# A change to a kernel

A Trainium2 kernel in raw Bass. Each change is traced through the code before it is run; then its result is given, and at the end why.

## The inputs

From the reference program:

~~~python
kernel_name = 'mk_recurrent_d2_jaxref_r8_bc4d9f'
~~~

The reference program's inputs, by name, type and shape:

~~~text
L0_attn_x: float32 [16, 256, 128]
L0_attn_gamma: float32 [128]
L0_attn_w_q: float32 [128, 1024]
L0_attn_w_kv: float32 [128, 2048]
L0_attn_null_kv: float32 [16, 4, 64]
L0_attn_q_scale: float32 [64]
L0_attn_k_scale: float32 [64]
L0_attn_w_out: float32 [1024, 128]
L0_ffn_gate_W: float32 [128, 8]
L0_ffn_gate_b: float32 [8]
L0_ffn_W1: float32 [8, 128, 512]
L0_ffn_b1: float32 [8, 512]
L0_ffn_W2: float32 [8, 512, 128]
L0_ffn_b2: float32 [8, 128]
L1_attn_Wq: float32 [128, 128]
L1_attn_Wk: float32 [128, 128]
L1_attn_Wv: float32 [128, 128]
L1_attn_Wfc: float32 [128, 128]
L1_attn_bfc: float32 [128]
L1_attn_gamma: float32 [128]
L1_attn_beta: float32 [128]
L1_ffn_Wg: float32 [128, 8]
L1_ffn_W1: float32 [8, 128, 512]
L1_ffn_b1: float32 [8, 512]
L1_ffn_W2: float32 [8, 512, 128]
L1_ffn_b2: float32 [8, 128]
~~~

## The kernel

This version passes the check below. Parts that the changes do not touch are left out, as marked.

~~~python
import concourse.bass as bass
from concourse import mybir
from contextlib import ExitStack
F32, I32 = mybir.dt.float32, mybir.dt.int32
ACT, ALU, AX = mybir.ActivationFunctionType, mybir.AluOpType, mybir.AxisListType
NB, N, D = 16, 256, 128
P = 128
T = NB * N
NT = T // P
H, DH = 16, 64
HC = H // 2
NNULL = 2
E, DFF = 8, 512
FC = DFF // P
BLK = 256
# ... lines 16 to 27 left out
ROW = D + 1
# ... lines 29 to 34 left out
NPAIR = H // 2
NU, NQ = 12, 8
# ... lines 37 to 45 left out
def ring_uses(g, part, more):
    return [u for u in RING_USES[g][part] if u[2] <= more]
def step_uses(b, g, part):
    more = min(2, NB - 1 - b) if isinstance(b, int) else 2
    extra = {(1, 1): "xt", (3, 1): "lg"}.get((g, part)) if isinstance(b, int) and b >= FB + 3 else None
# ... lines 51 to 58 stand in the diff
for _b in range(NB):
    for _u in step_order(_b):
        RING_AT[_b, _u] = RING_START + len(RING_AT)
RING_ALL = RING_START + len(RING_AT)
UNITS = [(0, 0), (0, 1), (0, 2), (0, 3), (1, 0), (1, 1), (1, 2), (1, 3), (0, 4), (0, 5), (1, 4), (1, 5)]
def block_kernel(nc, a):
# ... lines 65 to 70 left out
    with ctx:
# ... lines 72 to 75 left out
        bank = [ctx.enter_context(nc.psum_tensor(f"bank{i}", [P, 512], F32)) for i in range(8)]
        RING, SBANK, TBANK, MISC, OB = bank[0:2], bank[2:4], bank[4:6], bank[6], bank[7]
        const = sb("const", [P, C_END])
        ident, tri = const[:, C_ID:C_ID + P], const[:, C_TRI:C_TRI + P]
        nbias = const[:, C_NB:C_NB + 64]
        mask1 = const[:, C_M1:C_M1 + 256]
        ones = sb("ones", [P, P])
        fill = sb("fill", [P, FILL])
        pidx = sb("pidx", [P, 1])
        XN = sb("XN", [P, NT, ROW])
        RA = sb("RA", [P, NT * D])
        RS_ = sb("RS_", [P, NT, D])
        small = sb("small", [P, 640])
        qscale, gamma0, gamma1, beta1 = (small[:, i:i + 1] for i in range(4))
        kscale = small[:, 4:5]
        gateb = small[:, 8:16]
        wn = small[:, 16:48]
        bfc = small[:, 48:176]
        MV = small[:, 176:240].rearrange("p (n s) -> p n s", s=2)
        VE, RSTD, T1, T2 = (small[:, 240 + 32 * i:272 + 32 * i] for i in range(4))
        G1W, G2W = small[:, 368:400], small[:, 400:432]
        ST6 = small[:, 432:624].rearrange("p (n s) -> p n s", s=6)
        gw1, gw0 = small[:, 624:632], small[:, 632:640]
# ... lines 99 to 101 left out
        arena = sb("arena", [P, ARENA])
# ... lines 103 to 111 left out
        kT = take(2 * HC * N).rearrange("p (i c n) -> p i c n", i=2, c=HC)
        alibi = take(H * N).rearrange("p (h n) -> p h n", h=H)
        wqkv = take(3 * H * DH)
        Vt = take(2 * 2 * H * DH).rearrange("p (i t n) -> p i t n", i=2, t=2)
        OT0 = take(NPAIR * N).rearrange("p (c n) -> p c n", c=NPAIR)
        OT1 = take(NPAIR * N).rearrange("p (c n) -> p c n", c=NPAIR)
        OT = (OT0, OT1)
        wo0 = take(HC * D).rearrange("p (c n) -> p c n", c=HC)
        nvT = take(HC * 2 * H).rearrange("p (c n) -> p c n", c=HC)
        nvw = take(D, 2 * H)
        SPb = take(2 * 768).rearrange("p (i n) -> p i n", i=2)
        PTb = take(2 * 768).rearrange("p (i n) -> p i n", i=2)
        rB = take(NPAIR * N).rearrange("p (c n) -> p c n", c=NPAIR)
        xa = take(2 * N).rearrange("p (i n) -> p i n", i=2)
# ... lines 126 to 129 left out
        nkT = take(2 * H)
# ... lines 131 to 139 left out
        cT = take(N, 48)
# ... lines 141 to 147 stand in the diff
        at[0] = 0
# ... lines 149 to 171 left out
        GA = arena[:, 4096 + 1024 + 1600:4096 + 1024 + 1600 + 2 * NT * D].rearrange("p (k t n) -> p k t n", k=2, t=NT)
# ... lines 173 to 181 left out
        FFN0 = ffn_buffers(XNf[:, 0:SIZES[0]], spare[:, 0:SIZES[1]], spare[:, SIZES[1]:SIZES[1] + SIZES[2]],
                           RSf[:, 1536:1536 + SIZES[3]], RSf[:, 1536 + SIZES[3]:1536 + SIZES[3] + SIZES[4]],
                           RA[:, 0:SIZES[5]], RA[:, SIZES[5]:SIZES[5] + SIZES[6]])
        at[0] = 4096 + 1024 + 1600 + 2 * NT * D
# ... lines 186 to 194 stand in the diff
            "sn_full", "s_full", "scores_seen", "ttr_done", "sn_step", "exp_done", "nsub_done", "pn_done", "den_step", "pt_full",
            "pt_evac", "comb_ready", "comb_seen", "sp_seen", "comb_full", "comb_evac", "recip_out", "recip_in", "o_full", "o_evac", "o_scaled",
            "y_full", "y_evac",
            *[f"rows_in{q}" for q in range(NBUF)], *[f"w_in{q}" for q in range(NBUF)], "xT_full", "xT_evac", "h_full", "gelu_done",
# ... lines 199 to 202 left out
        class Chain:
            def __init__(self, eng, s):
                self.eng, self.s, self.n = eng, s, 0
            def __call__(self, ins):
                ins.then_inc(self.s, 1)
# ... lines 208 to 223 left out
        def rsqrt(eng, link, out, x, t1, t2, seed=True, rounds=3):
# ... lines 225 to 249 left out
        def norm_twice(v, link, src, i0, n):
            for i in range(i0, i0 + n):
                ins = v.bn_stats(ST6[:, i], src[:, i])
            link(ins)
            for i in range(i0, i0 + n):
                ins = v.bn_aggr(MV[:, i], ST6[:, i])
            link(ins)
            s = slice(i0, i0 + n)
            v.tensor_scalar(VE2[:, 0, s], MV[:, s, 1], EPS, None, ALU.add)
            link(v.tensor_scalar(VE2[:, 1, s], MV[:, s, 1], 1.0 + EPS, EPS * EPS, ALU.mult, ALU.add))
            rsqrt(v, link, RSTD2[:, :, s], VE2[:, :, s], T3[:, :, s], T4[:, :, s])
            v.scalar_tensor_tensor(out=NMR2[:, :, s], in0=MV[:, s, 0].unsqueeze(1).to_broadcast([P, 2, n]), scalar=-1.0,
                                   in1=RSTD2[:, :, s], op0=ALU.mult, op1=ALU.mult).then_inc(S["stats_ready"], 1)
        def first_norm(act, i0, n, stats):
            act.wait_ge(S["stats_ready"], stats)
            for i in range(i0, i0 + n):
                act.activation(XN[:, i, 0:D], RS_[:, i], ACT.Identity, bias=NMR2[:, 0, i:i + 1], scale=RSTD2[:, 0, i:i + 1])\
                   .then_inc(S["xn_ready"], 1)
        def second_norm(v, i0, n, stats):
            v.wait_ge(S["stats_ready"], stats)
            for i in range(i0, i0 + n):
                v.tensor_scalar(XN2[:, i], RS_[:, i], MV[:, i, 0:1], RSTD2[:, 1, i:i + 1], ALU.subtract, ALU.mult)\
                 .then_inc(S["xn2_ready"], 1)
# ... lines 273 to 277 left out
        te = lambda x: x.rearrange("p (t e) -> p t e", e=E)
        et = lambda x: x.rearrange("p (e t) -> p e t", e=E)
        cc = lambda lo, n: const[:, lo:lo + n]
        def masks(v, link, mem, M1):
            LG, EQ, TOT, INC, MX, KM, PZ, CNT, CMP = mem
            w8 = cc(C_W8, E).unsqueeze(1).to_broadcast([P, NT, E])
            up = lambda x: x.unsqueeze(2).to_broadcast([P, NT, E])
            link(v.tensor_reduce(MX, te(LG), AX.X, ALU.max))
            link(v.tensor_tensor(te(EQ), te(LG), up(MX), ALU.is_equal))
            link(v.tensor_tensor(te(EQ), te(EQ), w8, ALU.mult))
            link(v.tensor_reduce(KM, te(EQ), AX.X, ALU.max))
            v.tensor_tensor(te(M1), te(EQ), up(KM), ALU.is_equal).then_inc(S["mask_ready"], 1)
        def totals(v, mem, keep, before, total):
            TOT = mem[2]
            v.wait_ge(S["rank_full"], 1)
            v.tensor_copy(keep, before[:, 0:256])
            v.tensor_copy(et(TOT), te(total[:, 0:256]).rearrange("p t e -> p e t")).then_inc(S["rank_evac"], 1)
            v.wait_ge(S["rank_evac"], 1)
# ... lines 296 to 326 left out
            v.tensor_copy(slots[:, 0, :], KM).then_inc(S["slots_ready"], 1)
# ... lines 328 to 355 left out
            v.tensor_copy(RUN, ranked[:, 2 * E * n:2 * E * (n + 1)]).then_inc(S["rank_evac"], 1)
            link(v.tensor_reduce(VAL[:, t0:t0 + n].rearrange("p t k -> p (t k)"), te(EQ2[:, 0:2 * E * n]), AX.X, ALU.add))
            v.tensor_copy(slots[:, 0, t0:t0 + n], VAL[:, t0:t0 + n, 0])
            v.tensor_scalar(slots[:, 1, t0:t0 + n], VAL[:, t0:t0 + n, 1], -1.0, None, ALU.mult).then_inc(S["slots_ready"], 1)
# ... lines 360 to 416 left out
        def ffn_sync(sp, layer, nblk, base, scattered, first_rows=None):
# ... lines 418 to 427 left out
            def step(j, q):
                sp.wait_ge(S["xT_evac"], j + (base + 1))
                load_rows(j + NBUF, q)
                sp.wait_ge(S["ye_evac"], j + (base + 1))
                load_weights(j + NBUF, q)
# ... lines 433 to 467 left out
        def ffn_tensor(pe, layer, nblk, base, counts):
            XT, HB, YB = bank[0:2], bank[2:6], bank[6:8]
# ... lines 470 to 492 left out
            def step(j, q, i, more=2):
                if more >= 2:
                    turn(j + 2, (q + 2) % NBUF, i + (q + 2) // NBUF)
                if more >= 1:
                    up(j + 1, (q + 1) % NBUF, i + (q + 1) // NBUF)
                down(j, q)
# ... lines 499 to 507 left out
        def ffn_scalar(act, layer, nblk, base, counts):
            HB = bank[2:6]
# ... lines 510 to 535 left out
        def ffn_vector(v, layer, nblk, base, counts):
            XT, YB = bank[0:2], bank[6:8]
# ... lines 538 to 544 left out
            def add_b2(j, q, i):
                v.wait_ge(S["ye_full"], j + (base + 1))
                v.wait_ge(S[f"w_in{q}"], (i + (counts[q] + 1)) * 32)
                v.tensor_tensor(yb[:, q, :].rearrange("p (t d) -> p t d", t=2),
                                YB[q % 2][:, 0:2 * D].rearrange("p (t d) -> p t d", t=2),
                                b2b[:, q].unsqueeze(1).to_broadcast([P, 2, D]), ALU.add).then_inc(S["ye_evac"], 1)
# ... lines 551 to 554 left out
            def step(j, q, i, more=True):
                if not layer and not (isinstance(j, int) and j == 0):
                    silu2(j - 1, (q + NBUF - 1) % NBUF)
                if more:
                    evac_x(j + 2, (q + 2) % NBUF, i + (q + 2) // NBUF)
                add_b2(j, q, i)
# ... lines 561 to 566 left out
            for j in range(m, nblk):
                step(j, j % NBUF, j // NBUF, more=j + 2 < nblk)
            if not layer:
                silu2(nblk - 1, (nblk - 1) % NBUF)
# ... lines 571 to 580 stand in the diff
        first_tile = lambda m: 2 * SETS[m][0]
        set_tiles = lambda m: slice(2 * SETS[m][0], 2 * SETS[m][-1] + 2)
# ... lines 583 to 587 left out
        def _(sp):
            def load_x(h):
                s = slice(*XPART[h:h + 2])
                sp.dma_start(RS_[:, s], x_v[:, s]).then_inc(S[f"x_in{h}"], 16)
# ... lines 592 to 599 stand in the diff
                sp.dma_start(kscale[64 * h:64 * h + 64], a["L0_attn_k_scale"].unsqueeze(1)).then_inc(S["scales_in"], 16)
# ... lines 601 to 610 stand in the diff
            sp.dma_start(xe[1][NOROWS:NOROWS + BLK, :].rearrange("(p r) d -> p (r d)", p=P), fill[:, :]).then_inc(S["filled"], 16)
            def fill_part(i):
# ... lines 613 to 615 left out
                sp.dma_start(flat[i * n:i * n + 16 * k].rearrange("(p r) d -> p r d", p=16),
                             fill[0:16, :].unsqueeze(1).to_broadcast([16, k, FILL])).then_inc(S["filled"], 16)
            def load_xa(b, p):
                sp.dma_start(xa[:, p], RA[:, RB(b)]).then_inc(S[f"xa_in{p}"], 16)
            def next_xa(b, p):
                sp.wait_ge(S["sn_full"], b + 2)
                sp.wait_ge(S["ring_full"], ring_use(b, ("unit", NU - 1, 1)) + 1)
                load_xa(b + 3, 1 - p)
            def spread(b):
# ... lines 625 to 627 left out
                sp.dma_start(rdd, cT[2 * H:3 * H, :]).then_inc(S["recip_out"], 16)
# ... lines 629 to 685 left out
        def _(pool):
# ... lines 687 to 691 left out
            pool.memset(c15, 1.5).then_inc(S["c15_ready"], 1)
            pool.wait_ge(S["c15_ready"], 2)
            def squares(a_, use, slots=range(NQ)):
                for i in slots:
                    t, k = UNITS[i]
                    pool.wait_ge(S["ring_evac"], use(i) + 1)
                    if i >= 2:
                        pool.wait_ge(S["ss_done"], a_ * NQ + (i - 1))
                    r = raw[:, t, 512 * k:512 * k + 512]
                    pool.tensor_tensor(sq[:, i % 2], r, r, ALU.mult).then_inc(S["sq_done"], 1)
            def normalise(a_):
# ... lines 703 to 708 left out
                        pool.tensor_tensor(out, i0, i1, op).then_inc(S["newton"], 1)
                        n += 1
                        pool.wait_ge(S["newton"], a_ * 12 + n)
                for t in range(2):
                    for k in range(4):
                        pool.tensor_tensor(raw[:, t, 512 * k:512 * k + 512].rearrange("p (h d) -> p h d", d=DH),
# ... lines 715 to 720 stand in the diff
            def scale_out(b, p):
# ... lines 722 to 726 left out
            def residual0(m, k):
                t = set_tiles(m)
                if k == 0:
                    pool.wait_ge(S[f"x1_in{m % 2}"], (m // 2 + 1) * 32)
                    pool.wait_ge(S["y_evac"], 2 * SETS[m][-1] + 2)
                    ins = pool.tensor_tensor(RS_[:, t], RS_[:, t], XN[:, t, 0:D], ALU.mult)
                else:
                    pool.wait_ge(S["gated"], 2 * m + 1)
                    ins = pool.tensor_tensor(xr[:, t], xr[:, t], RS_[:, t], ALU.add)
                ins.then_inc(S["gated"], 1)
            def norm_root(m):
# ... lines 738 to 740 left out
                pool.tensor_scalar(T1[:, s], MV[:, s, 0], -1.0, None, ALU.mult).then_inc(S["root_step"], 1)
# ... lines 742 to 758 left out
            def step(b, tiles=(), normalised=False, group=None, choice=0):
                p = b % 2
                tiles = list(tiles)
                if b + 1 < NB and not normalised:
                    normalise(b + 1)
                if b + 2 < NB:
                    squares(b + 2, lambda i: ring_use(b, ("unit", i, 2)), range(2))
                if b > FB + 1:
                    norm_root(b - FB - 2)
                if b:
                    scale_out(b - 1, 1 - p)
                for i in range(2, NQ):
                    if b + 2 < NB:
                        squares(b + 2, lambda i: ring_use(b, ("unit", i, 2)), (i,))
                    if group is not None:
                        send_rows(group, choice, *((i - 2, i - 1) if i < 6 else (2 * i - 8, 2 * i - 6)))
                    n = 1 + (i > 5)
                    scatter_rows(pool, 0, 0, tiles[:n], "scattered")
                    tiles = tiles[n:]
                    if b > FB and i >= 6:
                        residual0(b - FB - 1, i - 6)
# ... lines 780 to 785 stand in the diff
            normalise(FB + 2)
# ... lines 787 to 804 left out
            def product(q):
                sl = slice(4 * q, 4 * q + 4)
                pool.wait_ge(S["silu_done"], q + 1)
                pool.tensor_tensor(RS_[:, sl], RS_[:, sl], GA[:, 0, sl], ALU.mult).then_inc(S["mixed_in"], 1)
            pool.wait_ge(S["attn1_done"], NT // 4)
            for q in range(8):
# ... lines 811 to 843 stand in the diff
                M = M12[:, t0:t0 + n].rearrange("p t k e -> p (t k e)")
                pe.wait_ge(S["mask_ready"], 2 + g)
                pe.wait_ge(S["rank_evac"], 1 + g)
                pe.matmul(out[:, 0:w].rearrange("p (t e) -> p t e", e=2 * E), ident, RUN.unsqueeze(1).to_broadcast([P, n + 1, 2 * E]),
# ... lines 848 to 851 left out
                mm.then_inc(S["rank_full"], 1)
            def turn1(m, out):
                t0, n = first_tile(m), 2 * len(SETS[m])
                pe.wait_ge(S["xn_ready"], NT + t0 + n)
# ... lines 856 to 858 left out
            def logits1(m, out):
                t0, n = first_tile(m), 2 * len(SETS[m])
                pe.wait_ge(S["gate1_in"], 16)
                for i in range(n):
# ... lines 863 to 872 stand in the diff
                    pe.wait_ge(S["ring_evac"], n - 1)
                if use[0] == "unit":
                    t, k = UNITS[use[1]]
                    mm = pe.matmul(RING[bnk][:, :], xa[:, p, t * P:(t + 1) * P], wqkv[:, 512 * k:512 * k + 512],
# ... lines 877 to 879 left out
                elif use[0] == "lg":
                    pe.wait_ge(S["ring_evac"], ring_use(b, ("xt", use[1], 0)) + 1)
                    mm = logits1(use[1], RING[bnk])
                else:
                    t, k = use[1] // 4, use[1] % 4
                    pe.wait_ge(S["qn_done"], b * NQ + (use[1] + 1 + NQ))
# ... lines 886 to 942 left out
            def step(b, p, i, more=2, before=True, flushed=False):
                g = RANK_STEP.get(b) if isinstance(b, int) else None
                def ring(c, part):
                    for use in step_uses(b, c, part):
                        if use == ("unit", 0, 2):
                            pe.wait_ge(S[f"xa_in{p}"], (i + 1) * 16)
                        ring_in(use, ring_bank(b, use), b, (p + use[2]) % 2)
                for c in range(NPAIR):
                    if c + 1 < NPAIR:
                        pe.wait_ge(S["ttr_done"], b * 16 + (2 * c + 2))
                        scores(p, c + 1)
                    elif more:
                        pe.wait_ge(S["ttr_done"], b * 16 + 16)
                        pe.wait_ge(S["ring_evac"], ring_use(b, ("qk", NQ - 1, 1)) + 1)
                        scores(1 - p, 0)
                    if c:
                        weigh(b, p, c - 1)
                    elif before and not flushed:
                        weigh(b - 1, 1 - p, NPAIR - 1)
                    ring(c, 0)
                    turn_p(b, c)
                    if c == 0 and before and not flushed:
                        turn_comb(b - 1)
                    if c == 3 and more:
                        if before:
# ... lines 968 to 1017 stand in the diff
            step(1, 1, 0)
            with pe.Fori(0, (FB - 1) // 2) as i:
                step(i * 2 + 2, 0, i + 1)
                step(i * 2 + 3, 1, i + 1)
# ... lines 1022 to 1024 left out
            pe.wait_ge(S["ring_evac"], ring_use(FB, ("unit", NU - 1, 1)) + 1)
# ... lines 1026 to 1028 left out
            for b in range(FB + 1, NB):
                step(b, b % 2, b // 2, more=min(2, NB - 1 - b), flushed=b == FB + 1)
            finish(NB - 1, 1)
            QK, OB1, SC, VB, RT, PT = bank[0:2], bank[2], bank[3], bank[4], bank[5], bank[7]
# ... lines 1033 to 1039 stand in the diff
                if b:
                    pe.wait_ge(S["v1_evac"], b)
# ... lines 1042 to 1081 left out
                                   start=True, stop=True)
                mm.then_inc(S["fc_full"], 1)
# ... lines 1084 to 1090 stand in the diff
            pe.wait_ge(S["pt_evac"], 16 * NB)
            pe.wait_ge(S["comb_evac"], NB)
# ... lines 1093 to 1116 left out
            pe.wait_ge(S["rank_evac"], 5)
# ... lines 1118 to 1123 left out
            pe.wait_ge(S["rank_evac"], 6)
# ... lines 1125 to 1135 left out
            ffn_tensor(pe, 1, NBLK1, NBLK0, loads1)
# ... lines 1137 to 1153 stand in the diff
            def logits1(m, src):
                t0, n = first_tile(m), 2 * len(SETS[m])
                return act.activation(LG[:, E * t0:E * (t0 + n)], src[:, 0:E * n], ACT.Copy)
            def ring_out(use, n_use, bnk, p):
# ... lines 1158 to 1160 left out
                if kind == "unit":
                    t, k = UNITS[n]
                    dst = raw[:, t, 512 * k:512 * k + 512] if k < 4 else Vt[:, p, t, 512 * (k - 4):512 * (k - 3)]
                    ins = act.activation(dst, src[:, :], ACT.Copy)
                elif kind in ("xt", "lg"):
                    ins = (tokens1 if kind == "xt" else logits1)(n, src)
                else:
                    t, k = n // 4, n % 4
                    s4 = src[:, :].rearrange("p (c n) -> p c n", c=4)
                    if k < 2:
                        ins = act.activation(qT[:, p, 4 * k:4 * k + 4, t * P:(t + 1) * P], s4, ACT.Copy, scale=qscale)
                    else:
                        ins = act.activation(kT[:, p, 4 * (k - 2):4 * (k - 2) + 4, t * P:(t + 1) * P], s4, ACT.Copy)
                ins.then_inc(S["ring_evac"], 1)
            def probs(b, p, c, k):
                act.wait_ge(S["ttr_done"], b * 16 + (2 * c + k + 1))
                h = 2 * c + k
                for t in range(2):
                    w = SPb[:, c % 2, 384 * k + P * t:384 * k + P * t + P * (t + 1)]
                    ins = act.activation(w, w, ACT.Exp, bias=nm[:, p, 16 * t + h:16 * t + h + 1], scale=-1.0,
                                         accum_out=den[:, p, 16 * t + h:16 * t + h + 1])
                ins.then_inc(S["exp_done"], 1)
# ... lines 1183 to 1185 left out
            def out_evac(b, p, i):
                act.wait_ge(S["o_full"], b * 4 + (i + 1))
                act.activation(OT[p][:, 2 * i:2 * i + 2], OB[:, :].rearrange("p (c n) -> p c n", c=2), ACT.Copy)\
# ... lines 1189 to 1195 stand in the diff
                for c in range(NPAIR):
                    if c == 0 and before:
                        out_evac(b - 1, 1 - p, 3)
                    elif c and c % 2 == 0:
                        out_evac(b, p, c // 2 - 1)
                    if c + 1 < NPAIR:
                        probs(b, p, c + 1, 0)
                    elif more:
                        probs(b + 1, 1 - p, 0, 0)
                    ring(c, 0)
                    if c + 1 < NPAIR:
                        probs(b, p, c + 1, 1)
                    elif more:
                        probs(b + 1, 1 - p, 0, 1)
                    if c == NPAIR - 1:
                        null_probs(b)
# ... lines 1212 to 1236 stand in the diff
            ffn_scalar(act, 0, NBLK0, 0, loads0)
            for b in range(FB + 1, NB):
# ... lines 1239 to 1248 stand in the diff
                act.wait_ge(S["qkv1_full"], b + 1)
                if b >= 2:
                    act.wait_ge(S["s1_full"], b - 1)
                act.activation(qk1[:, p], bank[p][:, :], ACT.Copy).then_inc(S["qk1_evac"], 1)
                if b >= 4:
                    act.wait_ge(S["o1_done"], b - 3)
                act.activation(v1[:, b % 4], bank[4][:, 0:N], ACT.Copy).then_inc(S["v1_evac"], 1)
# ... lines 1256 to 1322 left out
        def _(v):
            link = Chain(v, S["dve_step"])
            def sums(a_, i):
                t, k = UNITS[i]
                v.wait_ge(S["sq_done"], a_ * NQ + (i + 1))
                v.tensor_reduce(ss[:, t, 8 * k:8 * k + 8], sq[:, i % 2].rearrange("p (h d) -> p h d", d=DH),
                                AX.X, ALU.add).then_inc(S["ss_done"], 1)
            def seeds(a_):
                x, y, half = (m[:, :, :].rearrange("p t n -> p (t n)") for m in (ss, rn, xh))
                v.wait_ge(S["ss_done"], (a_ + 1) * NQ)
                v.tensor_scalar(x, x, 1e-24, None, ALU.max).then_inc(S["seed_step"], 1)
                v.wait_ge(S["seed_step"], a_ * 2 + 1)
                v.tensor_scalar(half, x, -0.5, None, ALU.mult)
                v.tensor_scalar(y.bitcast(I32), x.bitcast(I32), 1, None, ALU.logical_shift_right)\
                 .then_inc(S["seed_step"], 1)
# ... lines 1338 to 1374 stand in the diff
            def token_ids():
# ... lines 1376 to 1381 stand in the diff
                for t in range(2):
                    ins = v.tensor_tensor(snr[:, 32 * t:32 * t + 32].rearrange("p (h n) -> p h n", n=2),
                                          MISC[:, 32 * t:32 * t + 32].rearrange("p (h n) -> p h n", n=2),
                                          rn[:, t, 0:H].unsqueeze(2).to_broadcast([P, H, 2]), ALU.mult)
                ins.then_inc(S["sn_step"], 1)
# ... lines 1387 to 1392 left out
            def rows_max(b, p, c):
                v.wait_ge(S["s_full"], b * NPAIR + (c + 1))
                v.sem_inc(S["scores_seen"], 1)
                for k in range(2):
                    h = 2 * c + k
                    for t in range(2):
                        n = P * (t + 1)
                        ins = v.tensor_tensor_reduce(out=SPb[:, c % 2, 384 * k + P * t:384 * k + P * t + n],
# ... lines 1401 to 1403 left out
                    ins.then_inc(S["ttr_done"], 1)
            def turned(b, c):
# ... lines 1406 to 1412 left out
            def denominators(b, p):
# ... lines 1414 to 1419 left out
                v.reciprocal(comb[:, :, 2 * H:3 * H], dsum.rearrange("p (t h) -> p t h", t=2)).then_inc(S["rd1_done"], 1)
                v.wait_ge(S["rd1_done"], b + 1)
                for t in range(2):
                    ins = v.tensor_tensor(comb[:, t, 0:2 * H].rearrange("p (h n) -> p h n", n=2),
                                          pn[:, 32 * t:32 * t + 32].rearrange("p (h n) -> p h n", n=2),
                                          comb[:, t, 2 * H:3 * H].unsqueeze(2).to_broadcast([P, H, 2]), ALU.mult)
                ins.then_inc(S["comb_ready"], 1)
            def comb_out(b):
                v.wait_ge(S["comb_full"], b + 1)
                v.tensor_copy(cT, MISC[0:3 * H, 0:N]).then_inc(S["comb_evac"], 1)
# ... lines 1430 to 1433 left out
            def norm_rows(m):
                i0, n = first_tile(m), 2 * len(SETS[m])
                v.wait_ge(S["gated"], 2 * m + 2)
                for i in range(i0, i0 + n):
                    ins = v.bn_stats(ST6[:, i], xr[:, i])
                link(ins)
                for i in range(i0, i0 + n):
                    ins = v.bn_aggr(MV[:, i], ST6[:, i])
# ... lines 1442 to 1455 stand in the diff
                    elif more:
                        rows_max(b + 1, 1 - p, 0)
                    if c == 3 and isinstance(b, int) and b in RANK_STEP:
# ... lines 1459 to 1481 left out
                    if c == NPAIR - 1:
                        denominators(b, p)
# ... lines 1484 to 1499 stand in the diff
            comb_out(FB)
# ... lines 1501 to 1519 left out
            def residual(b):
# ... lines 1521 to 1525 left out
                for t in range(2):
                    ins = v.scalar_tensor_tensor(out=RS_[:, 2 * b + t], in0=OB1[:, t * D:(t + 1) * D],
# ... lines 1528 to 1627 left out
    alibi = np.zeros((P, H, N), np.float32)
# ... lines 1629 to 1643 left out
    nkp = np.zeros((2 * H, P), np.float32)
    nvT = np.zeros((P, HC, 2 * H), np.float32)
# ... lines 1646 to 1665 left out
~~~

## The check

Each version is built for the chip and then run in the instruction-level simulator with its race detector on. The run must end, and the outputs must be finite and agree with the reference within bounds. A version can fail by a data race, a semaphore race, a deadlock, NaN or inf, wrong values, a read of memory that it has not written, or a refusal by the build. The simulator fills memory that was never written with NaN and refuses most reads of bytes that still belong to an earlier tile.

## Change 1, to the kernel above

~~~diff
--- before.py
+++ after.py
@@ -51,8 +51,8 @@
     return ring_uses(g, part, more) + ([(extra, b - FB - 3, 0)] if extra else [])
 def step_order(b):
     return [u for g in range(NPAIR) for part in (0, 1) for u in step_uses(b, g, part)]
-RING_FIRST = [("unit", u, 0) for u in range(NU)] + [("qk", s, 0) for s in range(8)] + \
-             [("unit", u, 1) for u in range(8)]
+RING_FIRST = [("unit", u, 0) for u in range(NU)] + [("qk", 0, 0)] + \
+             [use for i in range(1, 8) for use in (("qk", i, 0), ("unit", i - 1, 1))] + [("unit", 7, 1)]
 RING_START = len(RING_FIRST)
 RING_STEP = len(step_order(0))
 RING_AT = {}
@@ -141,7 +141,6 @@
         attn_end = at[0]
         wqT = OT0[:, :, :].rearrange("p c n -> p (c n)")[:, 0:HC * P].rearrange("p (c n) -> p c n", c=HC)
         XN2 = qT[:, :, :, :].rearrange("p i c n -> p (i c n)").rearrange("p (t n) -> p t n", t=NT)
-        XNT = kT[:, :, :, :].rearrange("p i c n -> p (i c n)")
         pre = rB[:, :, :].rearrange("p c n -> p (c n)")[:, 0:10 * NT].rearrange("p (i j n) -> p i j n", i=5, j=2)
         nkp = rB[:, :, :].rearrange("p c n -> p (c n)")[0:2 * H, 512:640]
         VE2, RSTD2, T3, T4, NMR2 = (pre[:, i] for i in range(5))
@@ -186,9 +185,9 @@
         FFN1 = ffn_buffers(*[take(n) for n in SIZES])
         FFNB = (FFN0, FFN1)
         th = RA[:, SIZES[5] + SIZES[6]:SIZES[5] + SIZES[6] + 4 * D].rearrange("p (i n) -> p i n", i=2)
-        LG0 = RS_[:, :, :].rearrange("p t d -> p (t d)")[:, 1024:]
+        LG0 = OT1[:, :, :].rearrange("p c n -> p (c n)")
         S = {n: sem(n) for n in (
-            "const_in", "x_in0", "x_in1", "x_in2", "gate_in", "gate1_in", "gamma_in", "qkv_in", "scales_in", "w_in", "zero_done", "xe_zero", "ones_ready", "c15_ready", "dve_step",
+            "const_in", "x_in0", "x_in1", "x_in2", "gate_in", "gate1_in", "gamma_in", "wq_in", "wkv_in", "wq_scaled", "wkv_scaled", "nkp_in", "alibi_in", "lg_read", "scales_in", "w_in", "zero_done", "xe_zero", "ones_ready", "c15_ready", "dve_step",
             "stats_ready", "xn_ready", "xn2_ready", "tok_T", "tok_evac", "tok2_T", "tok2_evac", "logits_full", "lg_evac", "mask_ready",
             "rank_full", "rank_evac", "scale_ready", "nk_ready", "nk_full", "nk_evac", "wqT_full", "wqT_evac", "wn_full", "wn_evac", "owner_ready", "slots_ready", "scattered",
             "xa_in0", "xa_in1", "ring_full", "ring_evac", "sq_done", "ss_done", "seed_done", "newton", "qn_done", "seed_step", "pn_scaled",
@@ -571,10 +570,10 @@
         loads0 = (0,) * NBUF
         loads1 = tuple((NBLK0 + NBUF - 1 - q) // NBUF for q in range(NBUF))
         M1_0 = LG0[:, 256 * 2:256 * 3]
-        mem0 = [LG0[:, 0:256], LG0[:, 256:512], LG0[:, 1280:1536], LG0[:, 1792:2048], LG0[:, 2304:2336], LG0[:, 2336:2368],
-                LG0[:, 2400:2432], LG0[:, 2432:2496], LG0[:, 2496:2816]]
+        mem0 = [LG0[:, 0:256], LG0[:, 256:512], LG0[:, 768:1024], LG0[:, 1024:1280], LG0[:, 1280:1312], LG0[:, 1312:1344],
+                LG0[:, 1344:1376], LG0[:, 1376:1440], LG0[:, 1440:1760]]
         CNT0, CMP0 = mem0[7:9]
-        RANK0 = LG0[:, 2816:3072]
+        RANK0 = LG0[:, 1760:2016]
         xr = RA[:, :].rearrange("p (t d) -> p t d", d=D)
         XPART = (0, 4, 16, NT)
         SETS = [(0, 1), (2, 3), (4, 5), (6, 7)] + [(b,) for b in range(8, NB - 2)] + [(NB - 2, NB - 1)]
@@ -592,8 +591,9 @@
             load_x(0)
             sp.dma_start(gamma0, a["L0_attn_gamma"].unsqueeze(1)).then_inc(S["gamma_in"], 16)
             sp.dma_start(const[:, :], a["const"]).then_inc(S["const_in"], 16)
-            sp.dma_start(wqkv[:, 0:H * DH], a["L0_attn_w_q"]).then_inc(S["qkv_in"], 16)
-            sp.dma_start(wqkv[:, H * DH:3 * H * DH], a["L0_attn_w_kv"]).then_inc(S["qkv_in"], 16)
+            sp.dma_start(wqkv[:, 0:H * DH], a["L0_attn_w_q"]).then_inc(S["wq_in"], 16)
+            sp.dma_start(wqkv[:, H * DH:3 * H * DH], a["L0_attn_w_kv"]).then_inc(S["wkv_in"], 16)
+            sp.dma_start(nkp, a["nkp"]).then_inc(S["nkp_in"], 16)
             load_x(1)
             for h in range(2):
                 sp.dma_start(qscale[64 * h:64 * h + 64], a["L0_attn_q_scale"].unsqueeze(1)).then_inc(S["scales_in"], 16)
@@ -601,10 +601,9 @@
             load_x(2)
             sp.dma_start(gateb, a["L0_ffn_gate_b"].unsqueeze(0).to_broadcast([P, E])).then_inc(S["gate_in"], 16)
             sp.dma_start(gw0, a["L0_ffn_gate_W"]).then_inc(S["gate_in"], 16)
-            sp.dma_start(nkp, a["nkp"]).then_inc(S["w_in"], 16)
             sp.dma_start(nvT, a["nvT"]).then_inc(S["w_in"], 16)
             sp.dma_start(wo0, a["L0_attn_w_out"].rearrange("(c p) n -> p c n", p=P)).then_inc(S["w_in"], 16)
-            sp.dma_start(alibi, a["alibi"]).then_inc(S["w_in"], 16)
+            sp.dma_start(alibi, a["alibi"]).then_inc(S["alibi_in"], 16)
             sp.wait_ge(S["zero_done"], 2)
             sp.dma_start(xe[0].rearrange("r d -> (r d)").rearrange("(p r d) -> p r d", p=64, d=FILL),
                          fill[0:64, :].unsqueeze(1).to_broadcast([64, NBLK0 * BLK // 128, FILL])).then_inc(S["xe_zero"], 16)
@@ -715,6 +714,11 @@
                                            raw[:, t, 512 * k:512 * k + 512].rearrange("p (h d) -> p h d", d=DH),
                                            rn[:, t, 8 * k:8 * k + 8].unsqueeze(2).to_broadcast([P, 8, DH]),
                                            ALU.mult).then_inc(S["qn_done"], 1)
+            pool.wait_ge(S["gamma_in"], 16)
+            pool.wait_ge(S["wkv_in"], 16)
+            for k in range(2, 6):
+                w = wqkv[:, 512 * k:512 * k + 512]
+                pool.tensor_tensor(w, w, gamma0.to_broadcast([P, 512]), ALU.mult).then_inc(S["wkv_scaled"], 1)
             squares(0, lambda i: ring_use(-1, ("unit", i, 0)))
             normalise(0)
             squares(1, lambda i: ring_use(-1, ("unit", i, 1)))
@@ -780,6 +784,7 @@
             step(0)
             pool.wait_ge(S["xe_zero"], 16)
             pool.wait_ge(S["slots_ready"], 1)
+            pool.wait_ge(S["xn_ready"], NT)
             for b in range(1, FB):
                 step(b, range(8 * (b - 1), 8 * b))
             step(FB)
@@ -811,33 +816,24 @@
                 product(q)
         @block.tensor
         def _(pe):
-            def gate_logits(gw, XT, turned, out, groups):
-                def logits(g):
-                    pe.wait_ge(S["tok_evac"], g + 1)
-                    for i in range(4 * g, 4 * g + 4):
-                        mm = pe.matmul(out[:, E * i:E * i + E], XT[:, P * i:P * i + P], gw, start=True, stop=True)
-                    return mm
-                for g in groups:
-                    pe.wait_ge(S["xn_ready"], 4 * g + 4)
-                    if g >= 2:
-                        pe.wait_ge(S["tok_evac"], g - 1)
-                    for i in range(4):
-                        mm = pe.transpose(turned[g % 2][:, P * i:P * i + P], XN[:, 4 * g + i, 0:D], ident)
-                    mm.then_inc(S["tok_T"], 1)
-                    if g:
-                        pe.wait_ge(S["xn2_ready"], 4 * g + 4)
-                        if g >= 2:
-                            pe.wait_ge(S["tok2_evac"], g - 1)
-                        for i in range(4):
-                            mm = pe.transpose(TBANK[g % 2][:, P * i:P * i + P], XN2[:, 4 * g + i, :], ident)
-                        mm.then_inc(S["tok2_T"], 1)
-                    if g > groups[0]:
-                        logits(g - 1)
-                logits(groups[-1]).then_inc(S["logits_full"], 1)
+            def tokens(g):
+                pe.wait_ge(S["xn2_ready"], 4 * g + 4)
+                if g >= 2:
+                    pe.wait_ge(S["tok2_evac"], g - 1)
+                for i in range(4):
+                    mm = pe.transpose(TBANK[g % 2][:, P * i:P * i + P], XN2[:, 4 * g + i, :], ident)
+                mm.then_inc(S["tok2_T"], 1)
+            def logits(g):
+                pe.wait_ge(S["gate_in"], 32)
+                pe.wait_ge(S["tok2_evac"], g + 1)
+                x = RA[:, 512 * g:512 * g + 512] if g else xa[:, :, :].rearrange("p i n -> p (i n)")
+                for i in range(4):
+                    mm = pe.matmul(MISC[:, E * (4 * g + i):E * (4 * g + i + 1)], x[:, P * i:P * i + P], gw0, start=True, stop=True)
+                mm.then_inc(S["logits_full"], 1)
             def ranks(M1, before, total):
                 pe.wait_ge(S["mask_ready"], 1)
-                pe.matmul(before[:, 0:256], tri, M1, start=True, stop=True)
-                pe.matmul(total[:, 0:256], ones[:, :], M1, start=True, stop=True).then_inc(S["rank_full"], 1)
+                pe.matmul(before, tri, M1, start=True, stop=True)
+                pe.matmul(total, ones[:, :], M1, start=True, stop=True).then_inc(S["rank_full"], 1)
             def ranks1(g, out):
                 t0, n = group_tiles(g)
                 w = 2 * E * (n + 1)
@@ -863,10 +859,7 @@
                     mm = pe.matmul(out[:, E * i:E * i + E], RSf[:, P * (t0 + i):P * (t0 + i + 1)], gw1, start=True, stop=True)
                 return mm
             pe.wait_ge(S["const_in"], 16)
-            pe.wait_ge(S["xn2_ready"], 4)
-            for i in range(4):
-                mm = pe.transpose(TBANK[0][:, P * i:P * i + P], XN2[:, i, :], ident)
-            mm.then_inc(S["tok2_T"], 1)
+            tokens(0)
             def ring_in(use, bnk, b, p):
                 n = ring_use(b, use)
                 if not isinstance(n, int) or n >= 2:
@@ -968,50 +961,64 @@
                             pe.wait_ge(S["comb_evac"], b)
                         if g is not None:
                             pe.wait_ge(S["rank_evac"], 2 + g)
+                        if isinstance(b, int) and b == 0:
+                            pe.wait_ge(S["rank_evac"], 1)
                         null_scores(1 - p)
                     if c >= 4 and before:
                         if c == 4 and more:
                             pe.wait_ge(S["sn_step"], b * 3 + 4)
                         project(b - 1, 1 - p, (c - 4) // 2, c % 2)
                     ring(c, 1)
+                    if isinstance(b, int) and b == 0 and c == 1:
+                        ranks(M1_0, MISC[:, 0:256], MISC[:, 256:512])
                     if g is not None and c == 2:
                         pe.wait_ge(S["comb_evac"], b)
                         ranks1(g, MISC)
             def finish(b, p):
                 weigh(b, p, NPAIR - 1)
                 turn_comb(b)
-            pe.wait_ge(S["qkv_in"], 32)
+            def nulls():
+                pe.wait_ge(S["w_in"], 16 * 2)
+                pe.wait_ge(S["nk_ready"], 1)
+                pe.transpose(OB[:, 0:2 * H], nkp, ident[0:2 * H, 0:2 * H])
+                pe.wait_ge(S["ones_ready"], 1)
+                pe.matmul(OB[:, 2 * P:2 * P + 1], tri, ones[:, 0:1], start=True, stop=True)
+                for c in range(HC):
+                    mm = pe.matmul(OB[0:2 * H, P:2 * P], nvT[:, c], wo0[:, c], start=(c == 0), stop=(c == HC - 1))
+                mm.then_inc(S["nk_full"], 1)
+                for c in range(HC):
+                    mm = pe.transpose(SBANK[c // 4][:, P * (c % 4):P * (c % 4) + P], wqkv[:, P * c:P * c + P], ident)
+                mm.then_inc(S["wqT_full"], 1)
+            def null_weights():
+                pe.wait_ge(S["nk_evac"], 1)
+                pe.wait_ge(S["wqT_evac"], 1)
+                for c in range(HC):
+                    mm = pe.matmul(OB[:, 4 * c:4 * c + 4], wqT[:, c], nkT[:, 4 * c:4 * c + 4], start=True, stop=True)
+                mm.then_inc(S["wn_full"], 1)
             pe.wait_ge(S["tok2_evac"], 1)
             for use in RING_FIRST:
+                if use[0] == "unit" and use[2] == 0 and use[1] < 4 or use[1:] in ((8, 0), (9, 0)):
+                    k = UNITS[use[1]][1]
+                    pe.wait_ge(S["wq_scaled" if k < 2 else "wkv_scaled"], k % 2 + 1 if k < 2 else k - 1)
                 if use == ("qk", 0, 0):
-                    pe.wait_ge(S["gate_in"], 32)
-                    gate_logits(gw0, XNT, SBANK, MISC, range(4))
-                if use == ("unit", 0, 1):
-                    gate_logits(gw0, XNT, SBANK, MISC, range(4, NT // 4))
-                    pe.wait_ge(S["w_in"], 16 * 4)
-                    pe.wait_ge(S["nk_ready"], 1)
-                    pe.transpose(OB[:, 0:2 * H], nkp, ident[0:2 * H, 0:2 * H])
-                    pe.wait_ge(S["ones_ready"], 1)
-                    pe.matmul(OB[:, 2 * P:2 * P + 1], tri, ones[:, 0:1], start=True, stop=True)
-                    for c in range(HC):
-                        mm = pe.matmul(OB[0:2 * H, P:2 * P], nvT[:, c], wo0[:, c], start=(c == 0), stop=(c == HC - 1))
-                    mm.then_inc(S["nk_full"], 1)
-                    pe.wait_ge(S["tok2_evac"], NT // 4)
-                    for c in range(HC):
-                        mm = pe.transpose(TBANK[c // 4][:, P * (c % 4):P * (c % 4) + P], wqkv[:, P * c:P * c + P], ident)
-                    mm.then_inc(S["wqT_full"], 1)
-                if use == ("unit", 4, 1):
-                    pe.wait_ge(S["nk_evac"], 1)
-                    pe.wait_ge(S["wqT_evac"], 1)
-                    for c in range(HC):
-                        mm = pe.matmul(OB[:, 4 * c:4 * c + 4], wqT[:, c], nkT[:, 4 * c:4 * c + 4], start=True, stop=True)
-                    mm.then_inc(S["wn_full"], 1)
+                    nulls()
+                    tokens(1)
+                    logits(0)
+                    tokens(2)
+                    logits(1)
+                    tokens(3)
+                    logits(2)
+                    null_weights()
+                    logits(3)
                 ring_in(use, ring_bank(-1, use), -1, use[2])
-            pe.wait_ge(S["ones_ready"], 1)
-            ranks(M1_0, *SBANK)
+                if use[0] == "unit" and use[2] == 1 and use[1] >= 3:
+                    if use[1] < 7:
+                        tokens(use[1] + 1)
+                    if use[1] > 3:
+                        logits(use[1])
+            pe.wait_ge(S["lg_read"], 1)
             pe.wait_ge(S["wn_evac"], 1)
             null_scores(0)
-            pe.wait_ge(S["rank_evac"], 1)
             pe.wait_ge(S["ring_evac"], ring_use(-1, ("qk", NQ - 1, 0)) + 1)
             scores(0, 0)
             step(0, 0, 0, before=False)
@@ -1033,7 +1040,7 @@
             def qkv1(b):
                 p = b % 2
                 if b >= 12:
-                    pe.wait_ge(S["tok_evac"], NT // 4 + min(b - 12, 2) + 1)
+                    pe.wait_ge(S["tok_evac"], min(b - 12, 2) + 1)
                 x = RSf[:, b * N:(b + 1) * N]
                 pe.matmul(QK[p][:, 0:N], wq1, x, start=True, stop=True)
                 pe.matmul(QK[p][:, N:2 * N], wk1, x, start=True, stop=True)
@@ -1084,7 +1091,7 @@
             def turn_last(m):
                 turn1(m, RT).then_inc(S["tok_T"], 1)
             def logits_last(m):
-                pe.wait_ge(S["tok_evac"], NT // 4 + m - len(SETS) + 4)
+                pe.wait_ge(S["tok_evac"], m - len(SETS) + 4)
                 logits1(m, RT).then_inc(S["logits_full"], 1)
             pe.wait_ge(S["l1w_in"], 16 * 7)
             pe.wait_ge(S["ring_evac"], RING_ALL)
@@ -1137,17 +1144,15 @@
         @block.scalar
         def _(act):
             act.wait_ge(S["gamma_in"], 16)
-            act.wait_ge(S["tok2_T"], 1)
-            act.activation(xa[:, :, :].rearrange("p i n -> p (i n)"), TBANK[0][:, :], ACT.Copy, scale=gamma0)\
-               .then_inc(S["tok2_evac"], 1)
-            def tokens_out(groups):
-                for g in groups:
-                    act.wait_ge(S["tok_T"], g + 1)
-                    act.activation(XNT[:, 512 * g:512 * g + 512], SBANK[g % 2][:, :], ACT.Copy).then_inc(S["tok_evac"], 1)
-                    if g:
-                        act.wait_ge(S["tok2_T"], g + 1)
-                        act.activation(RA[:, 512 * g:512 * g + 512], TBANK[g % 2][:, :], ACT.Copy, scale=gamma0)\
-                           .then_inc(S["tok2_evac"], 1)
+            act.wait_ge(S["wq_in"], 16)
+            for k in range(2):
+                w = wqkv[:, 512 * k:512 * k + 512]
+                act.activation(w, w, ACT.Copy, scale=gamma0).then_inc(S["wq_scaled"], 1)
+            def tokens_out(g):
+                act.wait_ge(S["tok2_T"], g + 1)
+                dst = RA[:, 512 * g:512 * g + 512] if g else xa[:, :, :].rearrange("p i n -> p (i n)")
+                act.activation(dst, TBANK[g % 2][:, :], ACT.Copy).then_inc(S["tok2_evac"], 1)
+            tokens_out(0)
             def tokens1(m, src):
                 t0, n = first_tile(m), 2 * len(SETS[m])
                 return act.activation(RSf[:, P * t0:P * (t0 + n)], src[:, 0:P * n], ACT.Copy)
@@ -1189,7 +1194,7 @@
                    .then_inc(S["o_evac"], 1)
             def second_layer_norm(m):
                 normalise_tiles(act, xr, XN[:, :, 0:D], first_tile(m), 2 * len(SETS[m]), 4 + m, S["xn_ready"])
-            def step(b, p, more=2, before=True, x1=None):
+            def step(b, p, more=2, before=True, x1=None, first=False):
                 def ring(c, part):
                     for use in step_uses(b, c, part):
                         ring_out(use, ring_use(b, use), ring_bank(b, use), (p + use[2]) % 2)
@@ -1212,25 +1217,28 @@
                     ring(c, 1)
                     if c == 4 and x1:
                         second_layer_norm(x1 - 1)
+                    if first and c < 5:
+                        first_norm(act, 12 + 4 * c, 4, 3 if c else 2)
             for use in RING_FIRST:
                 if use == ("unit", 4, 0):
                     first_norm(act, 0, 4, 1)
                 if use == ("qk", 0, 0):
-                    first_norm(act, 4, 12, 2)
-                    tokens_out(range(4))
-                    act.wait_ge(S["scale_ready"], 1)
-                if use == ("unit", 0, 1):
-                    first_norm(act, 16, NT - 16, 3)
-                    tokens_out(range(4, NT // 4))
                     act.wait_ge(S["wqT_full"], 1)
                     for o in range(2):
-                        ins = act.activation(wqT[:, 4 * o:4 * o + 4], TBANK[o][:, :].rearrange("p (c n) -> p c n", c=4),
+                        ins = act.activation(wqT[:, 4 * o:4 * o + 4], SBANK[o][:, :].rearrange("p (c n) -> p c n", c=4),
                                              ACT.Copy)
                     ins.then_inc(S["wqT_evac"], 1)
+                    first_norm(act, 4, 8, 2)
+                    for g in range(1, 4):
+                        tokens_out(g)
+                    act.wait_ge(S["scale_ready"], 1)
                 ring_out(use, ring_use(-1, use), ring_bank(-1, use), use[2])
+                if use[0] == "unit" and use[2] == 1 and 3 <= use[1] < 7:
+                    tokens_out(use[1] + 1)
             for k in range(2):
                 probs(0, 0, 0, k)
-            step(0, 0, before=False)
+            step(0, 0, before=False, first=True)
+            act.wait_ge(S["slots_ready"], 1)
             step(1, 1)
             pairs(act, 2, FB, step)
             out_evac(FB, FB % 2, 3)
@@ -1239,10 +1247,10 @@
                 step(b, b % 2, more=min(2, NB - 1 - b), before=b > FB + 1, x1=b - FB - 1)
             out_evac(NB - 1, 1, 3)
             def turn_last(m):
-                act.wait_ge(S["tok_T"], NT // 4 + m - len(SETS) + 4)
+                act.wait_ge(S["tok_T"], m - len(SETS) + 4)
                 tokens1(m, bank[5]).then_inc(S["tok_evac"], 1)
             def logits_last(m):
-                act.wait_ge(S["logits_full"], 2 + m - len(SETS) + 4)
+                act.wait_ge(S["logits_full"], NT // 4 + m - len(SETS) + 4)
                 logits1(m, bank[5]).then_inc(S["lg_evac"], 1)
             def evac_qkv1(b):
                 p = b % 2
@@ -1338,37 +1346,26 @@
                 v.wait_ge(S["seed_step"], a_ * 2 + 2)
                 v.tensor_scalar(y.bitcast(I32), y.bitcast(I32), -1.0, RSQRT_MAGIC,
                                 ALU.mult, ALU.add).then_inc(S["seed_done"], 1)
+            R = 2 * H
             v.wait_ge(S["x_in0"], 16)
             norm_twice(v, link, RS_, 0, 4)
             second_norm(v, 0, 4, 1)
-            v.wait_ge(S["x_in1"], 16)
-            norm_twice(v, link, RS_, 4, 12)
-            v.wait_ge(S["scales_in"], 64)
-            link(v.tensor_scalar(T1[:, 0:1], qscale, kscale, 8.0, ALU.mult, ALU.mult))
-            v.tensor_copy(qscale, T1[:, 0:1]).then_inc(S["scale_ready"], 1)
-            for i in range(NQ):
-                sums(0, i)
-            seeds(0)
-            second_norm(v, 4, 12, 2)
-            v.wait_ge(S["x_in2"], 16)
-            norm_twice(v, link, RS_, 16, NT - 16)
-            second_norm(v, 16, NT - 16, 3)
-            v.wait_ge(S["scale_ready"], 1)
-            v.wait_ge(S["w_in"], 16 * 4)
-            v.wait_ge(S["xn_ready"], 4)
-            R = 2 * H
-            nk2 = RS_[0:R, 0, :]
+            v.wait_ge(S["nkp_in"], 16)
+            nk2 = PTb[0:R, 0, 0:P]
             link(v.tensor_tensor(nk2, nkp, nkp, ALU.mult))
             link(v.tensor_reduce(VE[0:R, 0:1], nk2, AX.X, ALU.add))
             link(v.tensor_scalar(VE[0:R, 0:1], VE[0:R, 0:1], 1e-24, None, ALU.max))
             rsqrt(v, link, RSTD[0:R, 0:1], VE[0:R, 0:1], T1[0:R, 0:1], T2[0:R, 0:1])
             v.tensor_scalar(nkp, nkp, RSTD[0:R, 0:1], None, ALU.mult).then_inc(S["nk_ready"], 1)
-            v.wait_ge(S["logits_full"], 2)
-            v.wait_ge(S["gate_in"], 32)
-            link(v.tensor_tensor(mem0[0].rearrange("p (t e) -> p t e", e=E),
-                                 MISC[:, 0:256].rearrange("p (t e) -> p t e", e=E),
-                                 gateb.unsqueeze(1).to_broadcast([P, NT, E]), ALU.add))
-            masks(v, link, mem0, M1_0)
+            v.wait_ge(S["scales_in"], 64)
+            link(v.tensor_scalar(T1[:, 0:1], qscale, kscale, 8.0, ALU.mult, ALU.mult))
+            v.tensor_copy(qscale, T1[:, 0:1]).then_inc(S["scale_ready"], 1)
+            v.wait_ge(S["scale_ready"], 1)
+            v.wait_ge(S["x_in1"], 16)
+            norm_twice(v, link, RS_, 4, 12)
+            for i in range(NQ):
+                sums(0, i)
+            seeds(0)
             v.wait_ge(S["nk_full"], 1)
             v.tensor_scalar(nkT, OB[:, 0:R], qscale, None, ALU.mult)
             link(v.tensor_copy(pidx[:, :], OB[:, 2 * P:2 * P + 1]))
@@ -1376,6 +1373,21 @@
                 return v.tensor_scalar(XN[:, :, D].bitcast(I32), const[:, C_JJ:C_JJ + NT], float(P), pidx[:, :], ALU.mult, ALU.add)
             token_ids()
             v.tensor_copy(nvw, OB[0:R, P:2 * P]).then_inc(S["nk_evac"], 1)
+            second_norm(v, 4, 12, 2)
+            v.wait_ge(S["x_in2"], 16)
+            norm_twice(v, link, RS_, 16, NT - 16)
+            v.wait_ge(S["wn_full"], 1)
+            v.tensor_copy(wn, OB[:, 0:R]).then_inc(S["wn_evac"], 1)
+            second_norm(v, 16, NT - 16, 3)
+            def first_logits():
+                v.wait_ge(S["logits_full"], NT // 4)
+                v.wait_ge(S["gate_in"], 32)
+                link(v.tensor_tensor(T2, RSTD2[:, 0], VE2[:, 1], ALU.mult))
+                link(v.tensor_tensor(T2, T2, RSTD2[:, 1], ALU.mult))
+                v.tensor_tensor(te(mem0[0]), te(MISC[:, 0:256]), T2.unsqueeze(2).to_broadcast([P, NT, E]), ALU.mult)\
+                 .then_inc(S["lg_read"], 1)
+                v.wait_ge(S["lg_read"], 1)
+                link(v.tensor_tensor(te(mem0[0]), te(mem0[0]), gateb.unsqueeze(1).to_broadcast([P, NT, E]), ALU.add))
             def null_scores(b, p):
                 v.wait_ge(S["sn_full"], b + 1)
                 v.wait_ge(S["newton"], b * 12 + 12)
@@ -1442,14 +1454,17 @@
                 ins.then_inc(S["rows_known"], 1)
             def step(b, p, more=2, routing=False, before=True, flushed=False, x1=None):
                 for c in range(NPAIR):
-                    if routing and c == 1:
+                    if routing and c == 0:
+                        masks(v, link, mem0, M1_0)
+                    if routing and c == 2:
+                        totals(v, mem0, RANK0, MISC[:, 0:256], MISC[:, 256:512])
                         v.wait_ge(S["ones_ready"], 1)
                         counts(v, link, mem0)
-                    if routing and c == 2:
+                    if routing and c == 4:
                         blocks(v, link, CNT0[:, 0:8], CNT0[:, 8:16], CNT0[:, 16:24], CNT0[:, 24:32], CMP0)
-                    if routing and c == 3:
+                    if routing and c == 5:
                         owners(v, link, 0, CNT0[:, 16:24], CMP0, mem0[1][0:1, 0:NJ])
-                    if routing and c == 5:
+                    if routing and c == 6:
                         rows(v, link, mem0, M1_0, RANK0)
                     if c + 1 < NPAIR:
                         rows_max(b, p, c + 1)
@@ -1484,16 +1499,15 @@
                         if before:
                             y_out(b - 1, 1)
             SUMS = {2: (0,), 3: (1,), 4: (2, 3), 5: (4, 5), 6: (6, 7)}
-            for i in range(4):
+            for i in range(6):
                 sums(1, i)
-            v.wait_ge(S["wn_full"], 1)
-            v.tensor_copy(wn, OB[:, 0:R]).then_inc(S["wn_evac"], 1)
-            for i in range(4, NQ):
+            first_logits()
+            for i in range(6, NQ):
                 sums(1, i)
-            totals(v, mem0, RANK0, *SBANK)
             null_scores(0, 0)
+            seeds(1)
+            v.wait_ge(S["alibi_in"], 16)
             rows_max(0, 0, 0)
-            seeds(1)
             step(0, 0, routing=True, before=False)
             step(1, 1)
             pairs(v, 2, FB, step)
~~~

### Trace

1. Hunks in order.
 - RING_FIRST: the eight "qk" uses of block 0 now interleave with the eight "unit" uses of block 1.
 - XNT (alias of kT) is removed.
 - LG0 moves from RS_ to OT1 (2048 words); mem0 and RANK0 get new offsets.
 - Semaphores: qkv_in is replaced by wq_in and wkv_in; wq_scaled, wkv_scaled, nkp_in, alibi_in and lg_read are new.
 - Sync: nkp is loaded early, and alibi gets its own semaphore.
 - Pool scales wqkv columns 1024:3072 by gamma0, and waits xn_ready NT before scattering.
 - PE: gate logits come from the XN2 transposes (xa, RA) into MISC; wqT goes through SBANK; ranks go into MISC in step 0; the tok_evac, tok_T and logits_full bases shift.
 - ACT scales wq, evacuates tokens unscaled, and runs first_norm inside step 0.
 - Vector: reordered prologue, first_logits, routing at other c.

2. Ring hazard on `raw`. Does unit(i,1) overwrite a slot that qk(i,0) still reads? The order is qk0, qk1, u0, qk2, u1, ..., qk7, u6, u7. UNITS[0..7] map to (t,k) = (i//4, i%4), as does qk. u(i) follows qk(i) on PE, matmuls complete in program order per the Trainium skill's TensorE page, and ACT writes raw only after that ring_full. The pool finished slot i before qk(i) through qn_done. Closed.

3. Scaled weights. Units 0..3 have k = 0,1,2,3 and wait wq_scaled 1, 2 and wkv_scaled 1, 2; units 8 and 9 have k = 4, 5 and wait 3, 4. Pool scales k = 2..5 in that order after wkv_in and gamma_in; ACT scales k = 0, 1 after wq_in. The tokens lose `scale=gamma0`, so x·(gamma·W) replaces (gamma·x)·W. The wqT transposes in nulls() read the scaled wq, so wn multiplies unscaled xa correctly. Pool operands are SBUF only.

4. Logits correction. XN = (x−m)r0 and XN2 = (x−m)r1, with r1 = VE2[1]^(−1/2). T2 = r0·VE2[1]·r1 = r0/r1, exactly the ratio needed. This requires rsqrt to leave x intact; its body is left out, and its signature has separate out, t1 and t2. Only MISC is in PSUM in that multiply.

5. XN2 aliases qT: tiles 0..15 are the p=0 half and 16..31 the p=1 half. qk(·,0) evacuates into the first half; tokens(0..3) precede qk0 on PE. qk(·,1) comes in step 0, after tokens(7) at unit(6,1). No overlap survives.

6. Prologue deadlock trace.
 - Vector reaches nk_ready after x_in0, nkp_in and its own chain, then sums(0) needs squares(0), which need units 0..7 evacuated; none of those needs the nulls.
 - Vector then waits nk_full. PE at qk0 runs nulls(), needing w_in 32 (nvT and wo0), nk_ready and ones_ready, so nk_full precedes tokens(1).
 - Vector's second_norm(4,12,2) follows nk_evac and feeds xn2_ready 16 for tokens(1..3).
 - ACT takes wqT_full, evacuates, runs first_norm(4,8), then tokens_out(1..3); logits(0..3) need tok2_evac 1..4.
 - null_weights waits nk_evac and wqT_evac; Vector's wn_full wait comes after second_norm(4,12). No cycle.

7. Later tokens. After unit(3,1) comes tokens(4); after unit(4,1), tokens(5) and logits(4); after unit(7,1), logits(7). tokens(6) waits tok2_evac 5, given by tokens_out(4) just after ring_out(unit 3,1). Vector stands in first_logits for logits_full 8 with sums(1,0..5) done, and squares(1,7) needs ss_done 14, which those six give. PE depends on none of squares(1) here.

8. MISC bank. The logits use columns 0:256; null_scores(0) waits lg_read 1, posted by the multiply that reads MISC. ranks waits mask_ready 1; Vector runs null_scores(0,0), reading MISC, before masks in step 0. ranks fills 0:256 and 256:512 with separate closed groups. null_scores at c == 3 waits rank_evac 1, posted by the second copy in totals. Vector at c=2 waits rank_full, while PE's ranks end c=1 and need scores whose rows_max Vector did at c=0. The placement of some turned calls is left out, but PE's c=1 weighs only pair 0.

9. OB, SBANK and TBANK: OB is read out under nk_evac and wn_evac before null_scores(0), SBANK under wqT_evac before scores(0,0), and TBANK under tok2_evac 8 through logits(7).

10. OT1 as scratch: the last range is 1760:2016 of 2048, and mem0 ranges, M1_0 (512:768) and RANK0 are disjoint. OT[1] is first written by ACT in step(1,1), after `act.wait_ge(S["slots_ready"], 1)`. Rows and owners come earlier on Vector, so their writes are over. Whether something outside Vector reads the owners row later is in left-out lines. wqT in OT0 is consumed by null_weights before out_evac(0,0,0).

11. Does first_norm in step 0 read rB or RS_ after reuse? The groups are 12, 16, 20, 24, 28, each four tiles, ending at 32, with stats 2 then 3. rB is rewritten by the reciprocal DMA only after comb_evac of block 0, which needs denominators over den and thus probs issued by ACT after c=4. ACT is strict FIFO, so the NMR2 and RSTD2 reads come earlier. RS_ now keeps x longer; later writes to it are partly in left-out lines. Pool scatters only after xn_ready 32.

12. xa[0] is now also read by logits(0). The first reload's wait is not printed. next_xa's pattern waits for null scores on sn_full, and null_scores(0) follows every logits on PE and implies tok2_evac 8.

13. Counts: logits_full ends at 8 = NT//4, matching the new base; tok_T and tok_evac start at 0, matching `m - len(SETS) + 4`; xn_ready still totals NT. nk2 in PTb is used before PTb's attention use. The alibi read is guarded by alibi_in 16 before rows_max. seeds(1) follows null_scores(0,0), which reads rn. Semaphores grow by six.

14. Forecast: no printed line yields a fault. The riskiest new access is the routing scratch in OT1, closed by ACT's slots_ready wait; next is first_norm's late read of RS_ and rB, closed for rB by the comb chain. What remains is unseen: later writes to RS_, and the owners row. A pass is expected.

Verdict before the run: it passes the check (chance of passing: 80 in 100).

### Result

The version passed the check. It also gave the right result on a Trainium2 chip.

## Why change 1 passed

A near version failed with a data race:

~~~text
RaceCondition: Single-core race (core 0)
READ(arena) without proper synchronization with prior op WRITE(arena) which is DVE instruction #192, but this READ is only synchronized with DVE instructions through #191.
Prior Instruction I-10559 : DVE TensorScalarPtr wait:S[seed_step]>=4 out=[dt.int32@arena_set+37376:[[38840, 128], [1, 64]]] in=[dt.int32@arena_set+37376:[[38840, 128], [1, 64]], -1, 1597463007] op0=AluOpType.mult reverse0=False op1=AluOpType.add reverse1=False apply_transpose=False is_tensor_scalar_addr=False is_scalar_tensor_tensor=False is_tensor_tensor_scan=False negate_second_output=False  update:S[seed_done]++1
[cut]
~~~

From that version to this one:

~~~diff
--- before.py
+++ after.py
@@ -1505,6 +1505,6 @@
             for i in range(6, NQ):
                 sums(1, i)
+            null_scores(0, 0)
             seeds(1)
-            null_scores(0, 0)
             v.wait_ge(S["alibi_in"], 16)
             rows_max(0, 0, 0)
~~~

One place that breaks is the end of Vector's prologue, where `null_scores(0, 0)` must read block 0's `rn` before `seeds(1)` overwrites it. The order `null_scores(0, 0)` then `seeds(1)` keeps it right.

`null_scores` waits `v.wait_ge(S["newton"], b * 12 + 12)`, which is 12 for b = 0, and reads `rn[:, t, 0:H]`. That wait covers block 0's Newton rounds and says nothing about block 1's seeds.

The near version ran `seeds(1)` first. The message's prior write waits `S[seed_step]>=4`, which is `a_ * 2 + 2` with a_ = 1, is in place over 64 int32 words, and updates `seed_done`. This is the last write of `seeds(1)`. The reader is cut from the message. Since only these two calls trade places, it is the `rn` read in `null_scores`, synchronized only through #191 although it follows on the same engine.

The message gives the rule for the check: a read needs synchronization with the earlier write. The Trainium skill's VectorE page agrees that a same-engine read after write is not made safe by the DRAIN. From the code, a wait alone would not have sufficed: `rn` would then hold block 1's data, so values would likely be wrong too (not run).

The trace in hindsight. The forecast was right. The deciding point is only a clause in step 13: "seeds(1) follows null_scores(0,0), which reads rn". It names the order that the near version breaks, but the trace does not develop it and ranks the OT1 scratch first.

Steps 4 (the body of `rsqrt`), 8 (some turned calls), 10 (later readers of the owners row), 11 (the reciprocal DMA into rB, later writes to RS_) and 12 (the first xa reload) rested partly on left-out lines. The pass settles those doubts for the simulator, and the chip run gave the right result.

To carry over. When a Vector prologue is reordered around a buffer reused per block, such as `rn`, check that each read of the old block is issued, and its completion waited for, before the next block's seeds overwrite it, and that its own wait covers the writer actually in front of it.
